# Decoder: attention front, then six layers of windowed attention and gated FFN

A Trainium2 kernel in raw Bass, and a series of changes to it. Each change is traced through the code, then its result is given.

After `front` fills `stream`, `stack` runs 24 rounds, one per layer and batch row, and two rounds that drain the pipeline; every round has four steps of 128 tokens. The engines issue the same steps as a software pipeline: projection works on the current tile, scores two tiles behind, attention three, the output projection four, and the FFN two rounds behind. TensorE multiplies and transposes, ScalarE moves PSUM to SBUF and evaluates exponentials and Gelu, VectorE does reductions, the products of the rotations and the additions to `stream`, GpSimd the sums of the rotations and the rescaling, and SP reloads weights once per layer. Counting semaphores that only grow, such as `f_p`, `fh` and `fadd`, order the engines, and `shared_bank` makes each user of bank 7 wait for the reader of the user before it.

## The inputs

The reference program's inputs, by name, type and shape:

~~~text
x: float32 [4, 512, 128]
ctx_1024: float32 [4, 77, 128]
L0_attn_W_query: float32 [128, 128]
L0_attn_W_key: float32 [128, 128]
L0_attn_W_value: float32 [128, 128]
L0_xattn_fm_w: float32 [8, 8]
L0_xattn_fm_b: float32 [8]
L0_xattn_fc_w: float32 [128, 256]
L0_xattn_fc_b: float32 [128]
L0_ffn_Wqkv: float32 [6, 128, 3072]
L0_ffn_q_scale: float32 [6, 64]
L0_ffn_k_scale: float32 [6, 64]
L0_ffn_Wo: float32 [6, 1024, 128]
L0_ffn_ln_g: float32 [6, 128]
L0_ffn_ln_b: float32 [6, 128]
L0_ffn_W1: float32 [6, 128, 682]
L0_ffn_b1: float32 [6, 682]
L0_ffn_W2: float32 [6, 341, 128]
L0_ffn_b2: float32 [6, 128]
~~~

## The kernel

This version passes the check below. Parts that the changes do not touch are left out, as marked.

~~~python
from contextlib import ExitStack
import numpy as np
import concourse.bass as bass
from concourse import mybir
ALU = mybir.AluOpType
ACT = mybir.ActivationFunctionType
AX = mybir.AxisListType
F32 = mybir.dt.float32
BF16 = mybir.dt.bfloat16
I32 = mybir.dt.int32
P = 128
D = 128
BATCH, SEQ = 4, 512
GPB = SEQ // P
DEPTH = 6
NIT = DEPTH * BATCH
HEADS, DH = 16, 64
INNER = HEADS * DH
WIN = 32
PAIRS = HEADS // 2
FF = 341
FCH = [(0, 128), (128, 128), (256, FF - 256)]
CTX = 77
XH, XE, XF = 16, 8, 16
ATT_SCALE = 1.0 / float(np.sqrt(128.0))
NEG = -1e30
RSQRT_MAGIC = float(0x5F3759DF)
LN_EPS = 1e-5
FFN_STEPS = [[0, 1], [2, 3, 4], [5, 6, 7, 8], [9]]
FJOBS = 10
DMAS_FFN = 10
# ... lines 32 to 62 left out
def causal_mask():
    q = np.arange(P)[:, None]
    return np.where(np.arange(P)[None, :] <= q, 0.0, NEG).astype(np.float32)
def head_mask():
    return (np.arange(P)[:, None] // XE == np.arange(XH)[None, :]).astype(np.float32)
def cnt(it, per, c):
    return it * per + c
def need(eng, semaphore, value):
    if isinstance(value, int) and value <= 0:
        return
    eng.wait_ge(semaphore, value)
def rsqrt_guess(v, y, w):
    return v.tensor_scalar(y.bitcast(I32), w.bitcast(I32), -0.5, RSQRT_MAGIC, ALU.mult, ALU.add)
def rsqrt_step(v, n, y, w, t):
    if n == 0:
        return v.scalar_tensor_tensor(out=t, in0=y, scalar=-0.5, in1=y, op0=ALU.mult, op1=ALU.mult)
    if n == 1:
        return v.tensor_tensor(t, t, w, ALU.mult)
    return v.scalar_tensor_tensor(out=y, in0=t, scalar=1.5, in1=y, op0=ALU.add, op1=ALU.mult)
def bcast(ap, axis, n):
    u = ap.unsqueeze(axis)
    shape = list(u.shape)
    shape[axis] = n
    return u.broadcast_to(shape)
def rows(dram, n):
    return bass.AP(tensor=dram.tensor, offset=dram.offset, ap=[[0, n]] + [list(x) for x in dram.ap])
def decoder(nc, a, out):
    with ExitStack() as ctx:
        def sb(name, shape, dt=F32):
            return ctx.enter_context(nc.sbuf_tensor(name, shape, dt))
        k = dict(
            bank=[ctx.enter_context(nc.psum_tensor(f"bank{i}", [P, 512], F32)) for i in range(8)],
# ... lines 95 to 97 left out
            hmask_d=nc.inline_tensor(head_mask(), "head_const").ap(),
            stream=sb("stream", [P, BATCH * GPB, D]),
            skip=sb("skip", [P, BATCH * GPB, D]),
            ident=sb("ident", [P, P]),
            identb=sb("identb", [P, P], BF16),
# ... lines 103 to 122 left out
def front(nc, part, a, k):
    bank, stream, skip, ident, identb, maskb, rot = (
        k[n] for n in ("bank", "stream", "skip", "ident", "identb", "maskb", "rot"))
    def sb(name, shape, dt=F32):
        return part.enter_context(nc.sbuf_tensor("front_" + name, shape, dt))
    def sem(name):
        return part.enter_context(nc.semaphore("front_" + name))
    NJ = XH // 4
    CW = 4 * CTX
# ... lines 132 to 148 left out
    wvT = sb("wvT", [P, P])
    cx = sb("cx", [CTX, BATCH, D])
    cxs = sb("cxs", [CTX, D])
    cxT = sb("cxT", [P, CTX])
# ... lines 153 to 203 left out
    with nc.Block() as block:
        @block.sync
        def _(sp):
            for b in range(BATCH):
                sp.dma_start(stream[:, GPB * b:GPB * (b + 1), :], x_d[:, GPB * b:GPB * (b + 1), :]).then_inc(s_x, 16)
            for dst, src in consts[:7]:
                sp.dma_start(dst, src).then_inc(s_w, 16)
            sp.wait_ge(s_zero, 1)
            with nc.allow_non_contiguous_dma(reason="8 x 8 transposed blocks"):
                for h in range(XH):
                    r = slice(XE * h, XE * h + XE)
                    sp.dma_start(bd[r, r], a["L0_xattn_fm_w"].rearrange("e d -> d e")).then_inc(s_bd, 16)
        @block.gpsimd
        def _(pool):
# ... lines 218 to 225 left out
            pool.tensor_copy(maskb[:, :, :], maskf[:, :, :]).then_inc(s_const, 1)
            for layer in range(DEPTH):
                for n, scl in enumerate((qscl, kscl)):
                    pool.tensor_tensor(
                        rot[:, layer, 2 * n:2 * n + 2, :].rearrange("p k (j d) -> p (k j) d", d=DH),
                        table[:, 2 * n:2 * n + 2, :].rearrange("p k (j d) -> p (k j) d", d=DH),
                        bcast(scl[:, layer, :], 1, 2 * GPB), ALU.mult).then_inc(s_const, 1)
        @block.tensor
        def _(pe):
# ... lines 235 to 242 left out
            with pe.Fori(0, BATCH) as b:
# ... lines 244 to 258 left out
                for i in range(GPB):
                    pe.wait_ge(s_pa, cnt(b, GPB, i + 1))
                    if i >= 2:
                        pe.wait_ge(s_paT, cnt(b, GPB, i - 1))
                    tb = bank[7] if i % 2 == 0 else bank[1]
                    for c in range(i + 1):
                        last = pe.transpose(tb[:, P * c:P * c + P], pa[:, i % 2, P * c:P * c + P], ident[:, :])
# ... lines 266 to 288 left out
                N = GPB * NJ
# ... lines 290 to 336 left out
        def _(act):
# ... lines 338 to 346 left out
            with act.Fori(0, BATCH) as b:
# ... lines 348 to 354 left out
                for i in range(GPB):
# ... lines 356 to 362 left out
                    if i >= 2:
                        act.wait_ge(s_pv, cnt(b, GPB, i - 1))
                    tb = bank[7] if i % 2 == 0 else bank[1]
                    act.copy(paT[:, i % 2, 0:w], tb[:, 0:w]).then_inc(s_paT, 1)
                act.wait_ge(s_cxT_p, cnt(b, 1, 1))
# ... lines 368 to 381 left out
                N = GPB * NJ
# ... lines 383 to 400 left out
        def _(dve):
            links = [0]
            def link(ins, wait=True):
                links[0] += 1
                ins.then_inc(s_link, 1)
                if wait:
                    dve.wait_ge(s_link, links[0])
            dve.wait_ge(s_x, 16 * BATCH)
            dve.wait_ge(s_w, 16 * len(consts))
            with dve.Fori(0, BATCH) as b:
                links[0] = 0
                def tile(j):
                    return stream[:, b * GPB + j, :]
                def norm(dst, signal):
                    layer_norm_tiles(dve, link, tile, st, mv, lw[:, 0, :], lw[:, 1, :], lw[:, 2, :], dst, signal)
# ... lines 416 to 438 left out
                N = GPB * NJ
# ... lines 440 to 472 left out
                dve.wait_ge(s_xn, cnt(b, 3, 3))
                dve.sem_inc(s_link, -links[0])
def stack(nc, part, a, k, out):
    bank, stream, skip, ident, identb, maskb, rot = (
        k[n] for n in ("bank", "stream", "skip", "ident", "identb", "maskb", "rot"))
    def sb(name, shape, dt=F32):
        return part.enter_context(nc.sbuf_tensor(name, shape, dt))
    def sem(name):
        return part.enter_context(nc.semaphore(name))
# ... lines 482 to 518 left out
    names = dict(
        zeroed="edges_zeroed", wq_in="wq_in", wk_in="wk_in", wv_in="wv_in", wo_in="wo_in", wf_in="ffn_weights_in",
        xs_r="xs_ready", xt_p="xT_made", xt_r="xT_ready", proj="proj_made", ab="cos_sin_ready", sqr="squares_ready",
        red="square_sums_ready", nr="norms_ready", rotd="rotated", qkn="qk_normed", v_r="values_ready",
        qkT_p="qkT_made", qkT_r="qkT_ready", sc="scores_made", sub="scores_read", ex="exp_ready", ps="prob_sums_ready",
        pn="prob_normed", pT_p="probT_made", pT_r="probT_ready", av="av_made", av_r="att_ready", aT_p="attT_made",
        aT_r="attT_ready", wo_p="attn_out_made", added="attn_added", misc="shared_bank_read", fx="ffn_x_ready",
        f_p="ffn_made", f1="ffn_shifted_ready", f2="ffn_shiftedT_ready", f3="ffn_normed", f4="ffn_normedT_ready",
        fg="ffn_gate_ready", fh="ffn_hidden_ready", fadd="ffn_added", link="dve_chain", flink="dve_ffn_chain",
        sum_r="out_summed", stored="out_stored", adp="att_add_done")
    s = {key: sem(name) for key, name in names.items()}
    class Step:
        def __init__(self, it, j):
            self.it, self.j = it, j
        def on(self, off):
            return not isinstance(self.it, int) or 0 <= GPB * self.it + self.j + off < GPB * NIT
        def count(self, per, off, c):
            return self.it * (per * GPB) + (per * (self.j + off) + c)
        def idx(self, off):
            return (self.j + off) % GPB
        def slot(self, off):
            return (self.it * GPB + (self.j + off)) % (BATCH * GPB)
        def par(self, off):
            return (self.j + off) % 2
    def round_on(it, back):
        return not isinstance(it, int) or 0 <= it - back < NIT
    def weights_due(it, back, dmas):
        return ((it - back) // BATCH + 1) * (16 * dmas)
    w_d = {n: a["L0_ffn_" + n] for n in ("Wqkv", "Wo", "ln_g", "ln_b", "W1", "b1", "W2", "b2")}
    LAST_LOOP = NIT
    def rounds(eng, body):
        for it in (0, 1):
            body(it)
        with eng.Fori(2, LAST_LOOP) as it:
            body(it)
        for it in (NIT, NIT + 1):
            body(it)
    with nc.Block() as block:
        @block.sync
        def _(sp):
            def load(layer, part_no):
                w = w_d["Wqkv"][layer, :, :]
                cols = slice(INNER * part_no, INNER * (part_no + 1))
                sp.dma_start(wqkv[:, cols], w[:, cols]).then_inc(s[("wq_in", "wk_in", "wv_in")[part_no]], 16)
            def load_wo(layer):
                sp.dma_start(wo[:, :, :], w_d["Wo"][layer, :, :].rearrange("(c p) d -> p c d", p=P)).then_inc(s["wo_in"], 16)
            def load_ffn(layer):
                sp.dma_start(w1[:, :], w_d["W1"][layer, :, :]).then_inc(s["wf_in"], 16)
                w2_d = w_d["W2"][layer, :, :]
                sp.dma_start(w2[:, 0:2, :], w2_d[0:2 * P, :].rearrange("(c p) d -> p c d", p=P)).then_inc(s["wf_in"], 16)
                lo, m = FCH[2]
                sp.dma_start(w2[0:m, 2, :], w2_d[lo:lo + m, :]).then_inc(s["wf_in"], 16)
                col = lambda v, n: v.rearrange("(p o) -> p o", o=1)
                sp.dma_start(lng[:, :], col(w_d["ln_g"][layer, :], 1)).then_inc(s["wf_in"], 16)
                sp.dma_start(lnb[:, :], col(w_d["ln_b"][layer, :], 1)).then_inc(s["wf_in"], 16)
                b1 = w_d["b1"][layer, :]
                for n in range(2):
                    sp.dma_start(b1c[:, 3 * n:3 * n + 2],
                                 b1[FF * n:FF * n + 2 * P].rearrange("(c p) -> p c", p=P)).then_inc(s["wf_in"], 16)
                    sp.dma_start(b1c[0:m, 3 * n + 2:3 * n + 3], col(b1[FF * n + lo:FF * n + lo + m], 1)).then_inc(s["wf_in"], 16)
                sp.dma_start(b2b[:, :], w_d["b2"][layer:layer + 1, :].broadcast_to([P, D])).then_inc(s["wf_in"], 16)
            with nc.allow_non_contiguous_dma(reason="bias columns"):
                for n in range(3):
                    load(0, n)
                load_wo(0)
                load_ffn(0)
                for layer in range(1, DEPTH):
                    g = BATCH * GPB * layer
                    for n in range(3):
                        sp.wait_ge(s["proj"], 8 * (g - 1) + (2, 4, 8)[n])
                        load(layer, n)
                    sp.wait_ge(s["wo_p"], g)
                    load_wo(layer)
                    sp.wait_ge(s["fadd"], BATCH * layer)
                    load_ffn(layer)
            sp.wait_ge(s["sum_r"], 1)
            sp.dma_start(out.rearrange("b (j p) d -> p (b j) d", p=P), skip[:, :, :]).then_inc(s["stored"], 16)
            sp.wait_ge(s["stored"], 16)
        @block.tensor
        def _(pe):
            front_job = [None]
            def shared_bank(reader, value):
                if front_job[0] is not None:
                    pe.wait_ge(*front_job[0])
                front_job[0] = (s[reader], value)
            def transpose_x(q):
                if not q.on(1):
                    return
                shared_bank("xt_r", q.count(1, 1, 1))
                pe.wait_ge(s["xs_r"], q.count(1, 1, 1))
                pe.transpose(bank[7][:, 0:P], xs[:, q.par(1), :], ident[:, :]).then_inc(s["xt_p"], 1)
            def ffn_job(q, n):
                if not round_on(q.it, 2):
                    return
                row = q.it - 2
                if n < 2:
                    shared_bank(("f1", "f2")[n], row + 1)
                elif n == 2:
                    shared_bank("f4", row + 1)
                elif n < 9:
                    shared_bank(("fg", "fh")[(n - 3) % 2], row * 3 + ((n - 3) // 2 + 1))
                else:
                    shared_bank("fadd", row + 1)
                b7 = bank[7]
                if n == 0:
                    pe.wait_ge(s["fx"], row + 1)
                    for c in range(GPB):
                        last = pe.transpose(b7[:, P * c:P * c + P], f_x[:, c, :], ident[:, :])
                elif n == 1:
                    pe.wait_ge(s["f1"], row + 1)
                    for c in range(GPB):
                        last = pe.transpose(b7[:, P * c:P * c + P], f_xT[:, P * c:P * c + P], ident[:, :])
                elif n == 2:
                    pe.wait_ge(s["wf_in"], weights_due(q.it, 2, DMAS_FFN))
                    pe.wait_ge(s["f3"], row + 1)
                    for c in range(GPB):
                        last = pe.transpose(b7[:, P * c:P * c + P], f_n[:, c, :], ident[:, :])
                elif n < 9:
                    c, value = (n - 3) // 2, (n - 3) % 2
                    lo, m = FCH[c]
                    if n == 3:
                        pe.wait_ge(s["f4"], row + 1)
                    col = lo if value else FF + lo
                    last = pe.matmul(b7[0:m, :], w1[:, col:col + m], f_nT[:, :], start=True, stop=True)
                else:
                    pe.wait_ge(s["fh"], row * 3 + 3)
                    for t in range(GPB):
                        for c, (lo, m) in enumerate(FCH):
                            last = pe.matmul(b7[:, P * t:P * t + P], f_h[0:m, c, P * t:P * t + P], w2[0:m, c, :],
                                             start=(c == 0), stop=(c == 2))
                last.then_inc(s["f_p"], 1)
            def transpose_qk(q):
                for n in range(4):
# ... lines 652 to 654 left out
                    if kind == 0:
                        need(pe, s["pT_r"], q.count(2, -4, half + 1))
                    else:
                        pe.wait_ge(s["qkT_r"], q.count(4, -2, half + 1))
                    for c in range(4):
# ... lines 660 to 663 left out
            def scores(q, half):
                b = bank[4 + half]
                if half == 0:
                    need(pe, s["av_r"], q.count(2, -4, 2))
                else:
                    need(pe, s["sub"], q.count(2, -3, 2))
                pe.wait_ge(s["qkT_r"], q.count(4, -2, 3 + half))
                j = q.idx(-2)
                first = 1 if j == 0 else 0
                pe.matmul(b[:, :], identb[:, :], bcast(maskb[:, first, :], 1, 4), start=True, stop=False,
                          skip_group_check=True)
# ... lines 675 to 687 left out
            def transpose_prob(q, half):
                pe.wait_ge(s["pn"], q.count(2, -3, half + 1))
                if q.on(-4):
                    pe.wait_ge(s["aT_r"], q.count(2, -4, half + 1))
                else:
                    need(pe, s["qkT_r"], q.count(4, -2, 3 + half))
                for c in range(4):
                    last = pe.transpose(bank[2 + half][:, P * c:P * c + P],
                                        prob[:, q.par(-3), 512 * half + P * c:512 * half + P * c + P], ident[:, :])
                last.then_inc(s["pT_p"], 1)
            def attend(q, half):
                if half == 0:
                    b = bank[6]
                    need(pe, s["av_r"], q.count(2, -4, 1))
                else:
                    b = bank[4]
                    if q.on(-2):
                        pe.wait_ge(s["sub"], q.count(2, -2, 1))
                    else:
                        pe.wait_ge(s["av_r"], q.count(2, -4, 2))
                pe.wait_ge(s["pT_r"], q.count(2, -3, half + 1))
# ... lines 709 to 711 left out
                for c in range(4):
                    pair = 4 * half + c
                    for w in range(4):
                        for hp in range(2):
                            half_w, wpar = w // 2, w % 2
                            r = slice(64 * half_w, 64 * half_w + 64)
                            v = (v_own if wpar else v_back)[r, j, DH * (2 * pair + hp):DH * (2 * pair + hp + 1)]
                            last = pe.matmul(b[WIN * w:WIN * w + WIN, DH * (2 * c + hp):DH * (2 * c + hp + 1)],
                                             pT[r, pair, 64 * hp + 32 * wpar:64 * hp + 32 * wpar + 32], v,
                                             start=True, stop=True)
                last.then_inc(s["av"], 1)
            def transpose_att(q, half):
                pe.wait_ge(s["av_r"], q.count(2, -4, half + 1))
                if q.on(-2):
                    pe.wait_ge(s["qkT_r"], q.count(4, -2, 3 + half))
                else:
                    need(pe, s["pT_r"], q.count(2, -4, half + 1))
                for c in range(4):
                    last = pe.transpose(bank[2 + half][:, P * c:P * c + P],
                                        att[:, 512 * half + P * c:512 * half + P * c + P], ident[:, :])
                last.then_inc(s["aT_p"], 1)
            def out_proj(q):
                shared_bank("added", q.count(1, -4, 1))
                pe.wait_ge(s["aT_r"], q.count(2, -4, 2))
                if q.j == 0:
                    pe.wait_ge(s["wo_in"], weights_due(q.it, 1, 1))
                for c in range(PAIRS):
                    last = pe.matmul(bank[7][:, 0:D], attT[:, c, :], wo[:, c, :], start=(c == 0), stop=(c == PAIRS - 1))
                last.then_inc(s["wo_p"], 1)
            def project(q, n):
# ... lines 742 to 744 left out
                if n < 2:
                    if n == 0:
                        pe.wait_ge(s["xt_r"], q.count(1, 0, 1))
                    need(pe, s["v_r"], q.count(4, -1, 3 + n))
                elif n < 6:
                    pe.wait_ge(s["ab"], q.count(4, 0, n - 1))
                else:
                    pe.wait_ge(s["v_r"], q.count(4, 0, n - 5))
                lo = P * q.j + (0 if n >= 6 else WIN)
                col = INNER * part_no + 512 * (n % 2)
                pe.matmul(bank[n % 2][:, :], xT[:, lo:lo + P], wqkv[:, col:col + 512],
                          start=True, stop=True).then_inc(s["proj"], 1)
            def body(it):
                first = Step(it, 0)
                if isinstance(it, int) and it > NIT:
                    front_job[0] = (s["added"], first.count(1, -5, 1))
                else:
                    front_job[0] = (s["xt_r"], first.count(1, 0, 1))
                for j in range(GPB):
                    q = Step(it, j)
                    if q.on(-2):
                        transpose_qk(q)
                    ffn_job(q, FFN_STEPS[j][0])
                    if q.on(-4):
                        transpose_att(q, 0)
                        transpose_att(q, 1)
                    if q.on(-2):
                        scores(q, 0)
                        scores(q, 1)
                    if q.on(-4):
                        out_proj(q)
                    if q.on(-3):
                        transpose_prob(q, 0)
                        transpose_prob(q, 1)
                    if len(FFN_STEPS[j]) > 1:
                        ffn_job(q, FFN_STEPS[j][1])
                    if q.on(-3):
                        attend(q, 0)
                    transpose_x(q)
                    if q.on(0):
                        for n in range(4):
                            project(q, n)
                    if len(FFN_STEPS[j]) > 2:
                        ffn_job(q, FFN_STEPS[j][2])
                    if q.on(-3):
                        attend(q, 1)
                    if q.on(0):
                        for n in range(4, 8):
                            project(q, n)
                    if len(FFN_STEPS[j]) > 3:
                        ffn_job(q, FFN_STEPS[j][3])
            pe.wait_ge(s["zeroed"], 3)
            transpose_x(Step(0, -1))
            rounds(pe, body)
        @block.scalar
        def _(act):
            def copy_x(q):
                if not q.on(2):
                    return
                need(act, s["xt_p"], q.count(1, 0, 1))
                act.copy(xs[:, q.par(2), :], stream[:, q.slot(2), :]).then_inc(s["xs_r"], 1)
            def shift_x(q):
                if not q.on(1):
                    return
                act.wait_ge(s["xt_p"], q.count(1, 1, 1))
                need(act, s["proj"], q.count(8, -2, 8))
                lo = WIN + P * q.idx(1)
                act.copy(xT[0:64, lo:lo + P], bank[7][0:64, 0:P])
                act.copy(xT[64:P, lo + 1:lo + 1 + P], bank[7][64:P, 0:P]).then_inc(s["xt_r"], 1)
            def store_qkT(q, n):
                kind, half = n // 2, n % 2
                act.wait_ge(s["qkT_p"], q.count(4, -2, n + 1))
                need(act, s["sc"], q.count(2, -3, 2))
                src = bank[2 + half][:, :].rearrange("p (c t) -> p c t", c=4)
                if kind == 0:
                    dst = qT[:, 4 * half:4 * half + 4, :]
                else:
                    lo = WIN + P * q.idx(-2)
                    dst = kT[:, 4 * half:4 * half + 4, lo:lo + P]
                act.copy(dst, src).then_inc(s["qkT_r"], 1)
            def store_attT(q, half):
                act.wait_ge(s["aT_p"], q.count(2, -4, half + 1))
                need(act, s["wo_p"], q.count(1, -5, 1))
                act.copy(attT[:, 4 * half:4 * half + 4, :].rearrange("p c t -> p (c t)"),
                         bank[2 + half][:, :]).then_inc(s["aT_r"], 1)
            def store_probT(q, half):
                act.wait_ge(s["pT_p"], q.count(2, -3, half + 1))
                need(act, s["av"], q.count(2, -4, 2))
                act.copy(pT[:, 4 * half:4 * half + 4, :].rearrange("p c t -> p (c t)"),
                         bank[2 + half][:, :]).then_inc(s["pT_r"], 1)
            def exponentials(q, half):
                act.wait_ge(s["sub"], q.count(2, -2, half + 1))
                need(act, s["pT_p"], q.count(2, -4, half + 1))
                act.activation(prob[:, q.par(-2), 512 * half:512 * half + 512], sdif[:, half, :],
                               ACT.Exp).then_inc(s["ex"], 1)
            def store_att(q, half):
                act.wait_ge(s["av"], q.count(2, -3, half + 1))
                need(act, s["aT_p"], q.count(2, -4, half + 1))
                act.copy(att[:, 512 * half:512 * half + 512], bank[6 if half == 0 else 4][:, :]).then_inc(s["av_r"], 1)
            def squares(q, n):
                act.wait_ge(s["proj"], q.count(8, 0, n + 1))
                need(act, s["red"], q.count(4, 0, n - 1))
                act.activation(sq[:, n % 2, :], bank[n % 2][:, :], ACT.Square).then_inc(s["sqr"], 1)
            def store_values(q, n):
                act.wait_ge(s["proj"], q.count(8, 0, 5 + n))
                need(act, s["av"], q.count(2, -4, 2))
                dst = v_own if n < 2 else v_back
                act.copy(dst[:, q.idx(0), 512 * (n % 2):512 * (n % 2) + 512], bank[n % 2][:, :]).then_inc(s["v_r"], 1)
            def ffn_job(q, n):
                if not round_on(q.it, 2):
                    return
                row = q.it - 2
                if n in (0, 1, 2, 3, 5, 7):
                    act.wait_ge(s["f_p"], row * FJOBS + (n + 1))
                if n == 0:
                    act.copy(f_xT[0:64, 0:SEQ], bank[7][0:64, :])
                    act.copy(f_xT[64:P, 1:SEQ + 1], bank[7][64:P, :]).then_inc(s["f1"], 1)
                elif n == 1:
                    act.copy(f_x[:, :, :].rearrange("p j d -> p (j d)"), bank[7][:, :]).then_inc(s["f2"], 1)
                elif n == 2:
                    act.activation(f_nT[:, :], bank[7][:, :], ACT.Identity, bias=lnb[:, 0:1],
                                   scale=lng[:, 0:1]).then_inc(s["f4"], 1)
                elif n in (3, 5, 7):
                    c = (n - 3) // 2
                    m = FCH[c][1]
                    if c > 0:
                        act.wait_ge(s["fh"], row * 3 + c)
                    act.activation(f_g[0:m, :], bank[7][0:m, :], ACT.Gelu,
                                   bias=b1c[0:m, 3 + c:4 + c]).then_inc(s["fg"], 1)
            def copy_row(it):
                if not round_on(it, 2):
                    return
                act.wait_ge(s["added"], (it - 1) * GPB)
                act.copy(f_x[:, :, :], stream[:, bass.ds(((it - 2) % BATCH) * GPB, GPB), :]).then_inc(s["fx"], 1)
            def body(it):
                copy_row(it)
                for j in range(GPB):
                    q = Step(it, j)
                    if q.on(-2):
                        for n in range(4):
                            store_qkT(q, n)
                    ffn_job(q, FFN_STEPS[j][0])
                    if q.on(-4):
                        store_attT(q, 0)
                        store_attT(q, 1)
                    if q.on(-3):
                        store_probT(q, 0)
                        store_probT(q, 1)
                    if q.on(-2):
                        exponentials(q, 0)
                        exponentials(q, 1)
                    if len(FFN_STEPS[j]) > 1:
                        ffn_job(q, FFN_STEPS[j][1])
                    if q.on(-3):
                        store_att(q, 0)
                    shift_x(q)
                    if q.on(0):
                        for n in range(4):
                            squares(q, n)
                    if len(FFN_STEPS[j]) > 2:
                        ffn_job(q, FFN_STEPS[j][2])
                    if q.on(-3):
                        store_att(q, 1)
                    if q.on(0):
                        for n in range(4):
                            store_values(q, n)
                    if len(FFN_STEPS[j]) > 3:
                        ffn_job(q, FFN_STEPS[j][3])
                    copy_x(q)
# ... lines 914 to 920 left out
            def normalise(q, kind):
                pool.wait_ge(s["nr"], q.count(1, -1, 1))
                pool.wait_ge(s["rotd"], q.count(2, -1, kind + 1))
                x = qk_c[:, q.par(-1), kind, :].rearrange("p (h d) -> p h d", d=DH)
                pool.tensor_tensor(x, x, bcast(nrm[:, q.par(-1), HEADS * kind:HEADS * (kind + 1)], 2, DH),
                                   ALU.mult).then_inc(s["qkn"], 1)
            def normalise_prob(q, half):
                pool.wait_ge(s["ps"], q.count(2, -2, half + 1))
                x = prob[:, q.par(-2), 512 * half:512 * half + 512].rearrange("p (c s) -> p c s", s=64)
                pool.tensor_tensor(x, x, bcast(pinv[:, half, :], 2, 64), ALU.mult).then_inc(s["pn"], 1)
            def rotate(q, kind):
                pool.wait_ge(s["ab"], q.count(4, 0, 2 * kind + 2))
                x = qk_c[:, q.par(0), kind, :]
                pool.tensor_tensor(x, x, qk_s[:, q.par(0), kind, :], ALU.add).then_inc(s["rotd"], 1)
            def body(it):
                for j in range(GPB):
                    q = Step(it, j)
                    if q.on(-1):
                        normalise(q, 0)
                        normalise(q, 1)
                    if q.on(-2):
                        normalise_prob(q, 0)
                        normalise_prob(q, 1)
                    if q.on(0):
                        rotate(q, 0)
                        rotate(q, 1)
# ... lines 947 to 951 left out
        def _(dve):
            links = [0]
            def link(ins):
                links[0] += 1
                ins.then_inc(s["link"], 1)
                return links[0]
            def linked(n):
                dve.wait_ge(s["link"], n)
            norm_link = [0]
            def norm_step(q, n):
# ... lines 962 to 969 left out
                if n == 1:
                    need(dve, s["qkn"], q.count(2, -3, 2))
                    norm_link[0] = link(rsqrt_guess(dve, y, w))
                    return
                ins = rsqrt_step(dve, (n - 2) % 3, y, w, ntmp[:, :])
                if n == 10:
                    ins.then_inc(s["nr"], 1)
                else:
                    norm_link[0] = link(ins)
            def score_max(q, half):
                dve.wait_ge(s["sc"], q.count(2, -2, half + 1))
                b = bank[4 + half][:, :].rearrange("p (c s) -> p c s", s=64)
                return link(dve.tensor_reduce(smax[:, half, :], b, AX.X, ALU.max))
            def score_sub(q, half, after):
                linked(after)
                need(dve, s["ex"], q.count(2, -3, half + 1))
                b = bank[4 + half][:, :].rearrange("p (c s) -> p c s", s=64)
                dve.tensor_tensor(sdif[:, half, :].rearrange("p (c s) -> p c s", s=64), b,
                                  bcast(smax[:, half, :], 2, 64), ALU.subtract).then_inc(s["sub"], 1)
            def prob_sum(q, half):
                dve.wait_ge(s["ex"], q.count(2, -2, half + 1))
                x = prob[:, q.par(-2), 512 * half:512 * half + 512].rearrange("p (c s) -> p c s", s=64)
                return link(dve.tensor_reduce(psm[:, half, :], x, AX.X, ALU.add))
            def prob_inv(q, half, after):
                linked(after)
                need(dve, s["pn"], q.count(2, -3, half + 1))
                dve.reciprocal(pinv[:, half, :], psm[:, half, :]).then_inc(s["ps"], 1)
            def add_attention(q):
                dve.wait_ge(s["wo_p"], q.count(1, -4, 1))
                x = stream[:, q.slot(-4), :]
                dve.tensor_tensor(x, bank[7][:, 0:D], x, ALU.add).then_inc(s["added"], 1)
            def cos_part(q, n):
                kind, half = n // 2, n % 2
                dve.wait_ge(s["sqr"], q.count(4, 0, n + 1))
                need(dve, s["qkT_p"], q.count(4, -2, 2 * kind + 2))
                dve.tensor_tensor(
                    qk_c[:, q.par(0), kind, 512 * half:512 * half + 512].rearrange("p (h d) -> p h d", d=DH),
                    bank[n % 2][:, :].rearrange("p (h d) -> p h d", d=DH),
                    bcast(table(q, 2 * kind), 1, 8), ALU.mult)
            def sin_part(q, n):
                kind, half = n // 2, n % 2
                b = bank[n % 2][:, :].rearrange("p (h r d) -> p h r d", r=2, d=DH // 2)
                dst = qk_s[:, q.par(0), kind, 512 * half:512 * half + 512].rearrange("p (h r d) -> p h r d", r=2, d=DH // 2)
                dve.tensor_tensor(dst[:, :, ::-1, :], b,
                                  bcast(table(q, 2 * kind + 1).rearrange("p (r d) -> p r d", r=2), 1, 8),
                                  ALU.mult).then_inc(s["ab"], 1)
            def table(q, kind):
                layer = q.it // BATCH
                lo = (layer * 4 + kind) * (GPB * DH) + q.j * DH
                flat = rot[:, :, :, :].rearrange("p l k n -> p (l k n)")
                return flat[:, lo:lo + DH] if isinstance(lo, int) else flat[:, bass.ds(lo, DH)]
            def square_sum(q, n):
                dve.wait_ge(s["sqr"], q.count(4, 0, n + 1))
                dve.tensor_reduce(ssq[:, q.par(0), 8 * n:8 * n + 8],
                                  sq[:, n % 2, :].rearrange("p (h d) -> p h d", d=DH),
                                  AX.X, ALU.add).then_inc(s["red"], 1)
            def ffn_norm(it):
                if not round_on(it, 2):
                    return
                dve.wait_ge(s["f2"], it - 1)
                def chain(ins, wait=True):
                    n = link(ins)
                    if wait:
                        linked(n)
                layer_norm_tiles(dve, chain, lambda j: f_x[:, j, :], st, mv, lw[:, 0, :], lw[:, 1, :], lw[:, 2, :],
                                 lambda j: f_n[:, j, :], lambda ins: ins.then_inc(s["f3"], 1))
            def ffn_job(q, n):
                if not round_on(q.it, 2):
                    return
                row = q.it - 2
                if n in (4, 6, 8):
                    c = (n - 3) // 2
                    m = FCH[c][1]
                    dve.wait_ge(s["f_p"], row * FJOBS + (n + 1))
                    dve.wait_ge(s["fg"], row * 3 + (c + 1))
                    dve.scalar_tensor_tensor(out=f_h[0:m, c, :], in0=bank[7][0:m, :], scalar=b1c[0:m, c:c + 1],
                                             in1=f_g[0:m, :], op0=ALU.add, op1=ALU.mult).then_inc(s["fh"], 1)
                elif n == 9:
                    dve.wait_ge(s["f_p"], row * FJOBS + (n + 1))
                    x = stream[:, bass.ds((row % BATCH) * GPB, GPB), :]
                    linked(link(dve.tensor_tensor(x, bank[7][:, :].rearrange("p (j d) -> p j d", d=D), x, ALU.add)))
                    dve.tensor_tensor(x, x, bcast(b2b[:, :], 1, GPB), ALU.add).then_inc(s["fadd"], 1)
            def body(it):
                links[0] = 0
                for j in range(GPB):
                    q = Step(it, j)
                    norm_step(q, 0)
                    ffn_job(q, FFN_STEPS[j][0])
                    norm_step(q, 1)
                    if q.on(-2):
                        m0 = score_max(q, 0)
                        norm_step(q, 2)
                        score_sub(q, 0, m0)
                        norm_step(q, 3)
                        m1 = score_max(q, 1)
                        norm_step(q, 4)
                        score_sub(q, 1, m1)
                    else:
                        for n in range(2, 5):
                            norm_step(q, n)
                    norm_step(q, 5)
                    if q.on(-4):
                        add_attention(q)
                    norm_step(q, 6)
                    if len(FFN_STEPS[j]) > 1:
                        ffn_job(q, FFN_STEPS[j][1])
                    norm_step(q, 7)
                    if q.on(-2):
                        p0 = prob_sum(q, 0)
                        norm_step(q, 8)
                        p1 = prob_sum(q, 1)
                        norm_step(q, 9)
                        prob_inv(q, 0, p0)
                        norm_step(q, 10)
                        prob_inv(q, 1, p1)
                    else:
                        for n in range(8, 11):
                            norm_step(q, n)
                    if q.on(0):
                        for n in range(4):
                            cos_part(q, n)
                            sin_part(q, n)
                            square_sum(q, n)
                    if len(FFN_STEPS[j]) > 2:
                        ffn_job(q, FFN_STEPS[j][2])
                    if j == 0:
                        ffn_norm(it)
                    if len(FFN_STEPS[j]) > 3:
                        ffn_job(q, FFN_STEPS[j][3])
                if links[0]:
                    linked(links[0])
                    dve.sem_inc(s["link"], -links[0])
            rounds(dve, body)
            dve.wait_ge(s["fadd"], NIT)
            dve.tensor_tensor(skip[:, :, :], skip[:, :, :], stream[:, :, :], ALU.add).then_inc(s["sum_r"], 1)
_INS = ['x', 'ctx_1024', 'L0_attn_W_query', 'L0_attn_W_key', 'L0_attn_W_value', 'L0_xattn_fm_w', 'L0_xattn_fm_b',
        'L0_xattn_fc_w', 'L0_xattn_fc_b', 'L0_ffn_Wqkv', 'L0_ffn_q_scale', 'L0_ffn_k_scale', 'L0_ffn_Wo',
        'L0_ffn_ln_g', 'L0_ffn_ln_b', 'L0_ffn_W1', 'L0_ffn_b1', 'L0_ffn_W2', 'L0_ffn_b2']
_OUTS = [((4, 512, 128), 'float32')]
def kernel(**inputs):
    import numpy as _np
    import concourse.bacc as _bacc
    from concourse import mybir as _mybir
    from concourse.bass_utils import run_bass_kernel_spmd as _run
    nc = _bacc.Bacc("TRN2", target_bir_lowering=False, num_devices=1)
    arrays, args = {}, {}
    for name in _INS:
        a = _np.ascontiguousarray(inputs[name])
        arrays[f"in_{name}_dram"] = a
        args[name] = nc.dram_tensor(f"in_{name}_dram", a.shape, _mybir.dt.from_np(a.dtype), kind="ExternalInput").ap()
    outs = []
    for i, (shape, dtype) in enumerate(_OUTS):
        dt = _mybir.dt.from_np(_np.dtype(dtype))
        outs.append(nc.dram_tensor(f"out_{i}_dram", shape, dt, kind="ExternalOutput").ap())
    decoder(nc, args, *outs)
    r = _run(nc, [arrays], core_ids=[0])
    got = tuple(r.results[0][f"out_{i}_dram"] for i in range(len(_OUTS)))
    return got[0]
~~~

## The check

Each version is built for the chip and then run in the instruction-level simulator with its race detector on. The run must end, and the outputs must be finite and agree with the reference within bounds. A version can fail by a data race (a PSUM bank conflict among them), a semaphore race, a deadlock, NaN or inf, wrong values, a read of memory that it has not written, or a refusal by the build. The simulator fills memory that was never written with NaN and refuses most reads of bytes that still belong to an earlier tile.

## Change 1, to the kernel above

~~~diff
--- before.py
+++ after.py
@@ -545,6 +545,7 @@
     def weights_due(it, back, dmas):
         return ((it - back) // BATCH + 1) * (16 * dmas)
     w_d = {n: a["L0_ffn_" + n] for n in ("Wqkv", "Wo", "ln_g", "ln_b", "W1", "b1", "W2", "b2")}
+    ONE_EARLY = 1
     LAST_LOOP = NIT
     def rounds(eng, body):
         for it in (0, 1):
@@ -589,7 +590,7 @@
                         load(layer, n)
                     sp.wait_ge(s["wo_p"], g)
                     load_wo(layer)
-                    sp.wait_ge(s["fadd"], BATCH * layer)
+                    sp.wait_ge(s["fadd"], BATCH * layer + ONE_EARLY)
                     load_ffn(layer)
             sp.wait_ge(s["sum_r"], 1)
             sp.dma_start(out.rearrange("b (j p) d -> p (b j) d", p=P), skip[:, :, :]).then_inc(s["stored"], 16)
@@ -618,7 +619,7 @@
                 elif n < 9:
                     shared_bank(("fg", "fh")[(n - 3) % 2], row * 3 + ((n - 3) // 2 + 1))
                 else:
-                    shared_bank("fadd", row + 1)
+                    shared_bank("fadd", row + 1 + ONE_EARLY)
                 b7 = bank[7]
                 if n == 0:
                     pe.wait_ge(s["fx"], row + 1)
@@ -802,6 +803,7 @@
                 if not q.on(2):
                     return
                 need(act, s["xt_p"], q.count(1, 0, 1))
+                need(act, s["fadd"], q.it - 3 + (1 if q.j >= 2 else 0) + ONE_EARLY)
                 act.copy(xs[:, q.par(2), :], stream[:, q.slot(2), :]).then_inc(s["xs_r"], 1)
             def shift_x(q):
                 if not q.on(1):
@@ -875,6 +877,7 @@
                 if not round_on(it, 2):
                     return
                 act.wait_ge(s["added"], (it - 1) * GPB)
+                need(act, s["f3"], it - 2)
                 act.copy(f_x[:, :, :], stream[:, bass.ds(((it - 2) % BATCH) * GPB, GPB), :]).then_inc(s["fx"], 1)
             def body(it):
                 copy_row(it)
@@ -1099,8 +1102,9 @@
                 if links[0]:
                     linked(links[0])
                     dve.sem_inc(s["link"], -links[0])
+            dve.sem_inc(s["fadd"], ONE_EARLY)
             rounds(dve, body)
-            dve.wait_ge(s["fadd"], NIT)
+            dve.wait_ge(s["fadd"], NIT + ONE_EARLY)
             dve.tensor_tensor(skip[:, :, :], skip[:, :, :], stream[:, :, :], ALU.add).then_inc(s["sum_r"], 1)
 _INS = ['x', 'ctx_1024', 'L0_attn_W_query', 'L0_attn_W_key', 'L0_attn_W_value', 'L0_xattn_fm_w', 'L0_xattn_fm_b',
         'L0_xattn_fc_w', 'L0_xattn_fc_b', 'L0_ffn_Wqkv', 'L0_ffn_q_scale', 'L0_ffn_k_scale', 'L0_ffn_Wo',
~~~

The change has VectorE add `ONE_EARLY` to `fadd` before its rounds, raises the printed waits on `fadd` by that amount, and adds waits on `fadd` in `copy_x` and on `f3` in `copy_row`. Two things are to be checked: whether every wait on `fadd` still stands for the same completed FFN row, and whether the counts awaited in `copy_x` and `copy_row` are reached without depending on those copies.

VectorE raises `fadd` in job 9 of `ffn_job`, once per row, on the second `tensor_tensor`, the one that adds `b2b`. With the increment in front, finishing row r brings the count to r + 2. TensorE's job 9 leaves `row + 1 + ONE_EARLY` for the next user of bank 7, so row 0 is awaited as 2, which the head start alone cannot supply. `load_ffn(1)` awaits 5, rows 0 to 3 plus one; the last wait is 25, all 24 rows plus one. Each wait names its old row.

`copy_x` at step (it, j) awaits it - 2 for j < 2 and it - 1 otherwise: rows it - 4 and it - 3 finished. Round 2 awaits 0 and 1, which the early increment supplies. From round 3 on, the `xt_p` wait in front needs a transpose issued behind `out_proj` of step (it - 1, 3), which itself awaited `fadd` at it - 1.

`copy_row` awaits `f3` at it - 2. In round 2 that is 0; from round 3 on, ScalarE's job 2 in round it - 1 already awaited an `f_p` count that TensorE gave after that `f3`. Neither wait depends on its own copy.

Verdict: it passes the check.

Result: the version passed the check.

## Change 2, on top of change 1

~~~diff
--- before.py
+++ after.py
@@ -869,8 +869,7 @@
                 elif n in (3, 5, 7):
                     c = (n - 3) // 2
                     m = FCH[c][1]
-                    if c > 0:
-                        act.wait_ge(s["fh"], row * 3 + c)
+                    need(act, s["fh"], row * 3 + c)
                     act.activation(f_g[0:m, :], bank[7][0:m, :], ACT.Gelu,
                                    bias=b1c[0:m, 3 + c:4 + c]).then_inc(s["fg"], 1)
             def copy_row(it):
~~~

The change replaces the wait on `fh` that ScalarE's `ffn_job` made only for `c > 0` with a `need` call made for every chunk. Two things are to be checked: whether `row * 3 + c` at `c = 0` is a count that `fh` reaches before that Gelu is due, and whether each write of `f_g` follows VectorE's last read of the previous chunk.

VectorE adds one to `fh` in each of jobs 4, 6 and 8, so the rows before `row` supply `row * 3`. At `c = 0` that is the count `need` awaits. ScalarE's job 3 has just waited for `f_p` at `row * FJOBS + 4`. TensorE issues that job after its job 9 of the row before, which stands behind `fh` at (row - 1) * 3 + 3, the same number: for row 1, `f_p` 14 follows `fh` 3. In row 0, `row` is a loop value, so `need` emits the wait, for 0, which holds at once. From row 1 on, the count has been reached when the Gelu is due.

Every chunk's Gelu writes the one buffer `f_g`, and the `scalar_tensor_tensor` that reads it carries the `fh` increment. VectorE's job for chunk c first waits for `fg` at `row * 3 + (c + 1)`, which comes from that Gelu itself. The awaited `row * 3 + c` can therefore come only from earlier chunks. Counts row * 3, row * 3 + 1 and row * 3 + 2 each place the write after the last read of the chunk before.

Verdict: it passes the check.

Result: the version passed the check.

## Change 3, to the kernel above

~~~diff
--- before.py
+++ after.py
@@ -867,8 +867,7 @@
                 elif n in (3, 5, 7):
                     c = (n - 3) // 2
                     m = FCH[c][1]
-                    if c > 0:
-                        act.wait_ge(s["fh"], row * 3 + c)
+                    need(act, s["fh"], row * 3 + c)
                     act.activation(f_g[0:m, :], bank[7][0:m, :], ACT.Gelu,
                                    bias=b1c[0:m, 3 + c:4 + c]).then_inc(s["fg"], 1)
             def copy_row(it):
~~~

In ScalarE's `ffn_job`, the change makes the wait on `fh` before the Gelu apply to all three chunks through `need`, instead of only the second and third. Two things are to be checked: whether VectorE's reads of `f_g` for one row end before the next row's first Gelu overwrites it, and whether the wait for `row * 3` can be met in the first FFN row.

VectorE reads `f_g` in jobs 4, 6 and 8, each a `scalar_tensor_tensor` with `in1=f_g[0:m, :]` that adds one to `fh`. Three such reads per row make `row * 3` the count at which every earlier row is done with the buffer. The first Gelu of a row is job 3, and it now awaits that count. Row 1's first Gelu awaits 3, which row 0's job 8 supplies; VectorE cannot reach 4 early, because row 1's job 4 needs `fg` at 4, the product of this Gelu. So the old row's reads end before the write. Chunks 1 and 2 await `row * 3 + 1` and `row * 3 + 2`, the same values the old line gave them.

Row 0 is handled in round 2, the first pass of `eng.Fori(2, LAST_LOOP)`. There `it` is a loop value, so `need` does not return and a wait for 0 is emitted, which any semaphore value meets. In later rows, ScalarE's `f_p` wait for job 3 already lies behind TensorE's job 9 of the row before, which awaited `fh` at that row's full count. The wait closes no circle.

Verdict: it passes the check.

Result: the version passed the check.

## Change 4, on top of change 2

~~~diff
--- before.py
+++ after.py
@@ -803,7 +803,6 @@
                 if not q.on(2):
                     return
                 need(act, s["xt_p"], q.count(1, 0, 1))
-                need(act, s["fadd"], q.it - 3 + (1 if q.j >= 2 else 0) + ONE_EARLY)
                 act.copy(xs[:, q.par(2), :], stream[:, q.slot(2), :]).then_inc(s["xs_r"], 1)
             def shift_x(q):
                 if not q.on(1):
~~~

The change removes the wait on `fadd` from `copy_x`, leaving the wait on `xt_p` before ScalarE copies a `stream` tile into `xs`. Two things are to be checked: whether the wait on `xt_p` places each read of `stream` after VectorE's last FFN addition to that slot, and whether it places each write of `xs` after the transpose that read the same half.

`copy_x` at step (it, j) reads tile 4it + j + 2 of `stream` and awaits `xt_p` at 4it + j + 1, given when tile 4it + j is transposed. TensorE issues that transpose at step (it, j - 1), or at (it - 1, 3) for j = 0. From round 3 on, either way it follows `out_proj` of (it - 1, 3), whose `shared_bank` call awaits the `fadd` count left by job 9 of row it - 3.

At step (4, 2), ScalarE reads tile 20, slot 4, which VectorE last changed for row 1 in round 3. The awaited `xt_p` is 19, from tile 18, transposed at (4, 1). At (3, 3) TensorE had waited for `fadd` 3, the early one plus rows 0 and 1. For j < 2 the row needed is it - 4, older still. Rows 0 to 3 have no earlier FFN addition. The reads stay ordered through TensorE.

The write goes to `xs[:, q.par(2), :]`, half j % 2. Its previous tenant is tile 4it + j, read by `transpose_x` from `xs[:, q.par(1), :]` one step before, and `xt_p` 4it + j + 1 is raised by exactly that transpose.

Verdict: it passes the check.

Result: the version passed the check.

## Change 5, on top of change 2

~~~diff
--- before.py
+++ after.py
@@ -1101,9 +1101,8 @@
                 if links[0]:
                     linked(links[0])
                     dve.sem_inc(s["link"], -links[0])
-            dve.sem_inc(s["fadd"], ONE_EARLY)
             rounds(dve, body)
-            dve.wait_ge(s["fadd"], NIT + ONE_EARLY)
+            dve.wait_ge(s["fadd"], NIT)
             dve.tensor_tensor(skip[:, :, :], skip[:, :, :], stream[:, :, :], ALU.add).then_inc(s["sum_r"], 1)
 _INS = ['x', 'ctx_1024', 'L0_attn_W_query', 'L0_attn_W_key', 'L0_attn_W_value', 'L0_xattn_fm_w', 'L0_xattn_fm_b',
         'L0_xattn_fc_w', 'L0_xattn_fc_b', 'L0_ffn_Wqkv', 'L0_ffn_q_scale', 'L0_ffn_k_scale', 'L0_ffn_Wo',
~~~

The change removes VectorE's increment of `fadd` before `rounds` and lowers its final wait to `NIT`, leaving the other uses of `ONE_EARLY` in place. Two things are to be checked: whether `fadd` can reach the counts awaited in `shared_bank` and before `load_ffn` without work that those waits hold back, and whether the wait for `NIT` covers every addition to `stream` before the final sum.

Job 9 on VectorE is now the only printed increment of `fadd`, so row 0 brings it to 1. For row 0, TensorE's job 9 leaves 0 + 1 + 1 = 2 for `out_proj` at step (2, 3). The second count needs row 1's job 9, which TensorE issues a round later, behind that wait. `load_ffn(1)` awaits 5, a row of the layer it loads. Neither count can come. The last wait for 24 does cover every row's additions, each counted on its second `tensor_tensor`.

A circle closes sooner, at `copy_x`. At step (2, 2) ScalarE awaits 2 - 3 + 1 + 1 = 1 while `fadd` is 0. VectorE's first increment is job 9 at (2, 3), behind `f_p` at 10. Jobs 0 to 8 give nine; TensorE's tenth follows `transpose_qk` of (2, 3), whose `else` branch awaits `qkT_r` at 4 * 9 + 1 = 37. `store_qkT` gives four per step from (0, 2), so nine steps through (2, 2) make 36. ScalarE's 37th stands behind the blocked `copy_x`. TensorE never reaches job 9, hence not `out_proj` of (2, 3) either, and all three engines stay parked.

Verdict: it deadlocks.

Result: the version deadlocked.

~~~text
DeadlockException: Deadlock detected!
simulate(): machine quiescent with 21 timeline(s) still parked — deadlock:
  Core 0: DVE waits for PE, PE waits for ACT, ACT waits for DVE.
  The program has branches, so an instruction said to be still to come may never run.
  Core 0: DVE is stuck at I-6732 (FusedRegOps, just before kernel.py:1052): ffn_made (Sem180) is 9 and must be >= 10. PE I-2536 (Matmult, kernel.py:627) adds 1 on each pass of its loop, and PE is stuck in that loop at I-3304; 29 more instructions would add to it.
~~~

## Change 6, on top of change 2

~~~diff
--- before.py
+++ after.py
@@ -876,7 +876,6 @@
                 if not round_on(it, 2):
                     return
                 act.wait_ge(s["added"], (it - 1) * GPB)
-                need(act, s["f3"], it - 2)
                 act.copy(f_x[:, :, :], stream[:, bass.ds(((it - 2) % BATCH) * GPB, GPB), :]).then_inc(s["fx"], 1)
             def body(it):
                 copy_row(it)
~~~

The change removes the wait on `f3` from `copy_row`, leaving the wait on `added` before ScalarE copies a row of `stream` into `f_x`. Two things are to be checked: whether VectorE's reads of `f_x` in `ffn_norm` for the previous row are ordered before that copy, and whether the wait on `added` covers all attention additions to the row copied.

In round it - 1, `ffn_norm` reads `f_x` for row it - 3 and yields the `f_n` tiles, signalled by `f3`. TensorE's job 2 awaits `f3` at that row plus one before it transposes the four `f_n` tiles, then adds to `f_p`. ScalarE's own job 2, at step 1 of the same round, awaits `f_p` at (it - 3) * 10 + 3. TensorE's transposes are matmuls, and the Trainium skill, "TensorE: Matmul & The Clock Gate", states that matmuls complete in program order, so that count includes job 2. ScalarE thus passes the norm before it starts round `it`, where `copy_row` stands first. For row 1 the count is `f_p` 3, awaited in round 2; the copy is in round 3. Row 0 has no earlier norm.

`add_attention` at step (it', j) adds to tile 4it' + j - 4 and raises `added` once per tile. The row copied in round `it` is it - 2, whose last tile is 4it - 5, so its addition is number 4it - 4. That is `(it - 1) * GPB`: in round 2 the wait is for 4, tiles 0 to 3, added during round 1. Every addition to the row precedes the copy.

Verdict: it passes the check.

Result: the version passed the check.
